# A change to a kernel

A Trainium2 kernel in raw Bass. Each change is traced through the code before it is run; then its result is given, and at the end why.

## The inputs

From the reference program:

~~~python
kernel_name = 'mk_decoder_preln_d4_seqx_r8_a0a6e4'
~~~

The reference program's inputs, by name, type and shape:

~~~text
x: float32 [16, 128, 128]
ctx_1024: float32 [16, 128, 128]
fside_SxS2_0: float32 [128, 128]
L0_attn_W_attn: float32 [128, 384]
L0_attn_W_proj: float32 [128, 128]
L0_xattn_ifgate_w: float32 [16, 384]
L0_xattn_ifgate_b: float32 [16]
L0_xattn_outnorm_w: float32 [128]
L0_ffn_w_gate: float32 [128, 8]
L0_ffn_w_noise: float32 [128, 8]
L0_ffn_Wd: float32 [8, 128, 64]
L0_ffn_bd: float32 [8, 64]
L0_ffn_Wu: float32 [8, 64, 128]
L0_ffn_bu: float32 [8, 128]
L1_attn_rotation_params: float32 [16, 8]
L1_attn_entangle_params: float32 [16, 8]
L1_xattn_ln_g: float32 [128]
L1_xattn_ln_b: float32 [128]
L1_xattn_cln_g: float32 [128]
L1_xattn_cln_b: float32 [128]
L1_xattn_Wq: float32 [128, 1024]
L1_xattn_Wkv: float32 [128, 128]
L1_xattn_Wo: float32 [1024, 128]
L1_xattn_Wff1: float32 [128, 1024]
L1_xattn_Wff2: float32 [512, 128]
L1_ffn_W1: float32 [512, 128]
L1_ffn_b1: float32 [512]
L1_ffn_W2: float32 [128, 512]
L1_ffn_b2: float32 [128]
L1_ffn_scale: float32 []
L2_attn_W_in: float32 [128, 512]
L2_attn_conv_w: float32 [256, 1, 4]
L2_attn_conv_b: float32 [256]
L2_attn_W_x: float32 [256, 96]
L2_attn_W_dt: float32 [64, 256]
L2_attn_b_dt: float32 [256]
L2_attn_A_log: float32 [256, 16]
L2_attn_D_param: float32 [256]
L2_attn_W_out: float32 [256, 128]
L2_xattn_W_q: float32 [128, 1024]
L2_xattn_W_k: float32 [128, 1024]
L2_xattn_W_v: float32 [128, 1024]
L2_xattn_W_out: float32 [1024, 128]
L2_xattn_b_out: float32 [128]
L2_ffn_w_gate: float32 [352, 128]
L2_ffn_w_up: float32 [352, 128]
L2_ffn_w_down: float32 [128, 352]
L3_attn_Wq: float32 [128, 512]
L3_attn_bq: float32 [512]
L3_attn_Wk: float32 [128, 512]
L3_attn_bk: float32 [512]
L3_attn_Wv: float32 [128, 512]
L3_attn_bv: float32 [512]
L3_attn_Wo: float32 [512, 128]
L3_attn_bo: float32 [128]
L3_attn_alpha: float32 [8, 64]
L3_attn_aug_param: float32 [1, 8, 64]
L3_attn_ln_scale: float32 [128]
L3_attn_ln_bias: float32 [128]
L3_xattn_w: float32 [1, 1, 128]
L3_xattn_u: float32 [1, 1, 128]
L3_ffn_gate_w: float32 [14, 128]
L3_ffn_w1: float32 [14, 128, 256]
L3_ffn_b1: float32 [14, 256]
L3_ffn_w2: float32 [14, 256, 128]
L3_ffn_b2: float32 [14, 128]
~~~

## The kernel

This version passes the check below. Parts that the changes do not touch are left out, as marked.

~~~python
from contextlib import ExitStack
import numpy as np
import concourse.bass as bass
from concourse import mybir
from concourse.alu_op_type import AluOpType as ALU
F32 = mybir.dt.float32
BF16 = mybir.dt.bfloat16
U32 = mybir.dt.uint32
I32 = mybir.dt.int32
ACT = mybir.ActivationFunctionType
AX = mybir.AxisListType
P = 128
# ... lines 13 to 15 left out
NQ = NB // QUAD
# ... lines 17 to 1091 left out
    LAST = NQ - 1
# ... lines 1093 to 1460 left out
def l0_mlstm_and_moe(nc, G):
# ... lines 1462 to 1468 left out
    with Scope(nc, G, "l0_mlstm") as s:
# ... lines 1470 to 1785 left out
        def _(dve):
# ... lines 1787 to 1813 left out
            def close(pair):
                out = hid[:, pair % 4, :, :, :]
                flat = out.rearrange("p b h d -> p b (h d)")
                dve.wait_ge(evened, pair + 1)
                x = G.x[:, 2 * pair:2 * pair + 2, :]
                nc.vector.tensor_tensor(x, x, flat, ALU.add).then_inc(added, 1)
                dve.wait_ge(added, pair + 1)
                for b in range(2 * pair, 2 * pair + 2):
                    link.note(nc.vector.bn_stats(G.st[:, b, :, :].rearrange("p a c -> p (a c)"), G.x[:, b, :]))
# ... lines 1823 to 1862 left out
            for b in range(NB):
# ... lines 1864 to 1881 left out
                if b >= 9 and b % 2 == 1:
                    close((b - 9) // 2)
# ... lines 1884 to 1900 left out
            close(PAIRS - 4)
            share(1)
            close(PAIRS - 3)
# ... lines 1904 to 1912 left out
            close(PAIRS - 2)
            share(2)
            close(PAIRS - 1)
# ... lines 1916 to 1980 left out
    LAST = NQ * NS - 1
# ... lines 1982 to 2394 left out
def l2_ffn_and_l3(nc, G):
# ... lines 2396 to 2399 left out
    LAST = NQ - 1
    with Scope(nc, G, "l23") as s:
# ... lines 2402 to 2465 left out
             "results_stored"))
        rows_loaded, fetched_set = ([s.sem(f"{n}_{k}") for k in range(2)] for n in ("rows_loaded", "fetched_set"))
        (x_evened, x_rounded, x_turned, x_copied, gu_made, gated, h_made, h_evened, h_rounded, h_turned, h_copied, f_made,
         f_added, rows_turned, w_turned, w_copied) = (s.sem(n) for n in (
             "x_evened", "x_rounded", "x_turned", "x_copied", "gu_made", "gated", "h_made", "h_evened", "h_rounded",
             "h_turned", "h_copied", "f_made", "f_added", "rows_turned", "w_turned",
             "w_copied"))
        (t_ready, t_scaled, t_normed0, t_normed1, t_turned, t_copied) = (
            s.sem(n) for n in ("t_ready", "t_scaled", "t_normed0", "t_normed1", "t_turned", "t_copied"))
        (own, blank, dec_set, q_made, q_set, qk_set, s_made, s_copied, s_turned, shifted, exped, p_set, p_turned, p_copied,
         v_made, p_made, v_set, fed_set, aug_set, prod_set, o_set, out_made, out_copied, keep_set, var_ready, rstd, applied, added) = (s.sem(n) for n in (
             "own", "blank", "dec_set", "q_made", "q_set", "qk_set", "s_made", "s_copied", "s_turned", "shifted", "exped", "p_set",
             "p_turned", "p_copied", "v_made", "p_made", "v_set", "fed_set", "aug_set", "prod_set", "o_set", "out_made",
             "out_copied", "keep_set", "var_ready", "rstd", "applied", "added"))
        (pool_own, r_ready, r_scaled, shift_set, r_set, r_added, m_ready, m_scaled, m_normed) = (
            s.sem(n) for n in ("pool_own", "r_ready", "r_scaled", "shift_set", "r_set", "r_added",
                               "m_ready", "m_scaled", "m_normed"))
        (m_turned, m_copied, rated, less_max, e_exped, gates_set, gates_turned, gates_copied, h1_made, gelued, y_made, summed,
         bias_made, biased, finished, stored) = (s.sem(n) for n in (
             "m_turned", "m_copied", "rated", "less_max", "e_exped", "gates_set", "gates_turned", "gates_copied", "h1_made",
             "gelued", "y_made", "summed", "bias_made", "biased", "finished", "stored"))
        G.stored = True
        Q_BANK, K_BANK, S_BANK, T_BANK, V_BANK, P_BANK, O_BANK = (0, 1), (2, 3), 4, 4, (0, 1), (2, 3), (4, 4, 5, 4)
        G_BANK, U_BANK, X_BANK, F_BANK, HT_BANK, N_BANK = (5, 4), (6, 7), 4, (2, 7, 7, 7), ((0, 1), (5, 6), (5, 6), (5, 6)), 0
        Y_BANK, M_BANK, B_BANK, R_BANK, H_BANK = (5, 4), 6, 7, (0, 1), (2, 3)
        LOADS, STORES = ((0, 4), (4, 12), (12, TILES)), ((0, 8), (8, 16), (16, TILES))
        tiles_in = lambda g: range(QUAD * g, min(QUAD * (g + 1), TILES))
        tiles_of_pair = lambda p: range(2 * p, min(2 * p + 2, TILES))
        first_pair = lambda gg: PAIRS * (gg // GROUPS) + 2 * (gg % GROUPS)
        last_pair = lambda gg: first_pair(gg) + (1 if gg % GROUPS < GROUPS - 1 else 0)
        group_of = lambda n: GROUPS * (n // PAIRS) + n % PAIRS // 2
        begun_at = {first_pair(gg): gg for gg in range(GROUPS * NQ)}
        ended_at = {last_pair(gg): gg for gg in range(GROUPS * NQ)}
        expert = lambda t: we["experts"][:, t * X:(t + 1) * X] if t < FIXED else chosen[:, t - FIXED, :]
        w1 = lambda t, c: expert(t)[:, c * P:(c + 1) * P]
        w2 = lambda t, c: expert(t)[:, EC * P + c * D:EC * P + (c + 1) * D]
        b1 = lambda t, c: expert(t)[:, EC * P + EC * D + c:EC * P + EC * D + c + 1]
        by_tiles = lambda a: a.rearrange("(t p) d -> p t d", p=P)
        block = s.block()
        quad = lambda q: slice(q * QUAD, (q + 1) * QUAD)
        blocks = lambda a: a.rearrange("p (n k) -> p n k", k=FP4)
        wgT, wuT = (G.pack["l2_mamba"][:, n * I:(n + 1) * I] for n in range(2))
        wdT = G.pack["l2_mamba"][:, 2 * I:2 * I + 3 * D].rearrange("p (c d) -> p c d", c=3)
        @block.sync
        def _(sp):
            every = G.aps["l3_moe"][:, E:E + E * X]
            def load_rows(q):
                sp.wait_ge(scattered, 16 * 2 * QUAD * (q + 1))
                after(sp, rows_up, GROUPS * (q - 1))
                if q == 0:
                    sp.wait_ge(o_set, CH * NQ)
                    sp.wait_ge(s_made, NQ)
                for lo, hi in LOADS:
                    sp.dma_start(rows[:, q % 2, lo:hi, :], by_tiles(sorted_in[q])[:, lo:hi, :]).then_inc(rows_loaded[lo > 0], 16)
            def load_chosen(q):
                sp.wait_ge(owners_set, q + 1)
                after(sp, y_made, PAIRS * q)
                numbers = [sp.alloc_register(f"owner_{q}_{m}") for m in range(MORE)]
                sp.reg_load(numbers, owners[0:1, q, :])
                for m in range(MORE):
                    e = sp.snap(numbers[m], min_val=0, max_val=E - 1)
                    sp.dma_start(chosen[:, m, :], every[:, bass.ds(e * X, X)]).then_inc(chosen_loaded, 16)
            def store_results(q, part):
                lo, hi = STORES[part]
                sp.wait_ge(y_copied, GROUPS * q + (hi + QUAD - 1) // QUAD)
                sp.dma_start(by_tiles(sorted_out[q])[:, lo:hi, :], results[:, lo:hi, :]).then_inc(results_stored, 16)
            def store(q):
                sp.wait_ge(finished, q + 1)
                sp.dma_start(G.out[:, quad(q), :], G.x[:, quad(q), :]).then_inc(stored, 16)
            lead.sync(sp)
            sp.wait_ge(blank, 1)
            for q in range(NQ):
                sp.dma_start(by_tiles(sorted_in[q]), nothing[:].unsqueeze(1).broadcast_to([P, TILES, D])).then_inc(empty, 16)
            load_rows(0)
            load_chosen(0)
            for q in range(NQ):
                store_results(q, 0)
                if q + 1 < NQ:
                    load_rows(q + 1)
                store_results(q, 1)
# ... lines 2546 to 2554 stand in the diff
            def turn_weights():
                for n, rows_of in enumerate((wf["wg"], wf["wu"])):
                    for c, (lo, rows) in enumerate(IC):
                        nc.tensor.transpose(G.ps[:, 4 + n, c * P:c * P + rows], rows_of[0:rows, c * P:(c + 1) * P],
                                            G.c["ident"][0:rows, 0:rows])
                for c, (lo, rows) in enumerate(IC):
                    mm = nc.tensor.transpose(G.ps[0:rows, 6, c * P:(c + 1) * P], wf["wd"][:, lo:lo + rows], G.c["ident"])
                mm.then_inc(w_turned, 1)
            def turn_wkv():
                for q in range(NQ):
                    for j in range(QUAD):
                        mm = nc.tensor.transpose(G.ps[:, q, j * P:(j + 1) * P], G.wkv[:, q * QUAD + j, :], G.c["ident"])
                    mm.then_inc(rows_turned, 1)
            def turn_x(f):
                pe.wait_ge(x_rounded, f + 1)
                after(pe, p_copied, f - 1)
                after(pe, h_made, QUAD * f)
                for j in range(QUAD):
                    mm = nc.tensor.transpose(G.ps[:, X_BANK, j * P:(j + 1) * P], xq[:, j * P:(j + 1) * P], G.c["ident"])
                mm.then_inc(x_turned, 1)
            def gate_up(f, j):
                pe.wait_ge(x_copied, f + 1)
                if j == 0:
                    after(pe, h_copied, QUAD * f)
                if j == 1:
                    after(pe, f_added, f)
                if j > 1:
                    pe.wait_ge(h_made, QUAD * f + j - 1)
                nc.tensor.matmul(G.ps[:, G_BANK[j % 2], 0:I], xqT[:, j * P:(j + 1) * P], wgT, start=True, stop=True)
                nc.tensor.matmul(G.ps[:, U_BANK[j % 2], 0:I], xqT[:, j * P:(j + 1) * P], wuT, start=True, stop=True).then_inc(gu_made, 1)
            def turn_hidden(f, j):
                pe.wait_ge(h_rounded, 2 * f + j // 2 + 1)
                after(pe, h_copied, QUAD * f + j - 1)
                for c, (lo, rows) in enumerate(IC):
                    mm = nc.tensor.transpose(G.ps[0:rows, HT_BANK[f][j % 2], c * P:(c + 1) * P], hid[:, j, lo:lo + rows], G.c["ident"])
                mm.then_inc(h_turned, 1)
            def down(f):
                turn_hidden(f, 0)
                for j in range(QUAD):
                    if j + 1 < QUAD:
                        turn_hidden(f, j + 1)
                    pe.wait_ge(h_copied, QUAD * f + j + 1)
                    for c, (lo, rows) in enumerate(IC):
                        mm = nc.tensor.matmul(G.ps[:, F_BANK[f], j * P:(j + 1) * P], hidT[0:rows, j % 2, c, :], wdT[0:rows, c, :], start=c == 0,
                                              stop=c == 2)
                    mm.then_inc(f_made, 1)
            def project(q, j):
                pe.wait_ge(o_set, CH * (q + 1))
                if j == 0:
                    pe.wait_ge(p_copied, q + 1)
                    pe.wait_ge(h_made, QUAD * min(q + 3, NQ))
                    if O_BANK[q] in HT_BANK[LAST]:
                        pe.wait_ge(h_copied, QUAD * NQ)
                    nc.tensor.matmul(G.ps[:, O_BANK[q], :], G.c["ones_row"], w["bo"].unsqueeze(1).broadcast_to([1, QUAD, D]), start=True,
                                     stop=False, skip_group_check=True)
                for c in range(CH):
                    mm = nc.tensor.matmul(G.ps[:, O_BANK[q], j * P:(j + 1) * P], o[:, c, j * P:(j + 1) * P],
                                          w["wo"][:, c * D:(c + 1) * D], start=False, stop=c == CH - 1, skip_group_check=True)
                if j == QUAD - 1:
                    mm.then_inc(out_made, 1)
            def turn_attended(q):
                pe.wait_ge(t_normed0, 2 * (q + 1))
                pe.wait_ge(t_normed1, 2 * (q + 1))
                after(pe, v_set, CH * q)
                for j in range(QUAD):
                    mm = nc.tensor.transpose(G.ps[:, N_BANK, j * P:(j + 1) * P], G.xn[:, q * QUAD + j, :], G.c["ident"])
                mm.then_inc(t_turned, 1)
            def queries_keys(q):
                pe.wait_ge(t_copied, q + 1)
                after(pe, fed_set, CH * q)
                for c in range(CH):
                    if c > 0 and 0 < q < LAST:
                        project(q - 1, c - 1)
                    after(pe, qk_set, CH * q + max(c - 1, 0))
                    nc.tensor.matmul(G.ps[:, Q_BANK[c % 2], :], w["wq"][:, c * P:(c + 1) * P], G.xnT[:, quad(q), :], start=True, stop=True)
                    nc.tensor.matmul(G.ps[:, K_BANK[c % 2], :], w["wk"][:, c * P:(c + 1) * P], G.xnT[:, quad(q), :], start=True, stop=True)\
                      .then_inc(q_made, 1)
                if 0 < q < LAST:
                    project(q - 1, QUAD - 1)
            def attend(q):
# ... lines 2635 to 2936 left out
        def _(dve):
# ... lines 2938 to 3127 left out
            def take_biases(q):
                dve.wait_ge(bias_made, q + 1)
                after(dve, scattered, 16 * 2 * QUAD * (q + 1))
                nc.vector.tensor_tensor(G.xn[:, quad(q), :], G.xn[:, quad(q), :], heads4(G.ps[:, B_BANK, :]), ALU.add).then_inc(biased, 1)
            def combine(q):
                dve.wait_ge(fetched_set[q % 2], 16 * 2 * QUAD * (q // 2 + 1))
                dve.wait_ge(biased, q + 1)
                for k in range(2):
                    for j in range(QUAD):
                        b = q * QUAD + j
                        nc.vector.scalar_tensor_tensor(G.xn[:, b, :], fetched[:, q % 2, k, j, :], weight[:, q, k, j:j + 1], G.xn[:, b, :],
                                                       ALU.mult, ALU.add).then_inc(summed, 1)
                    dve.wait_ge(summed, QUAD * (2 * q + k + 1))
            def close(q):
                link(nc.vector.tensor_scalar(G.xn[:, quad(q), :], G.xn[:, quad(q), :], 100.0, -100.0, ALU.min, ALU.max))
                nc.vector.tensor_tensor(G.x[:, quad(q), :], G.x[:, quad(q), :], G.xn[:, quad(q), :], ALU.add).then_inc(finished, 1)
# ... lines 3144 to 3180 left out
                if q == LAST:
                    received_here(0)
                subtract_top(q)
                if q == LAST:
                    below_max(0)
                if 0 < q < LAST:
                    stats(q - 1)
                shares(q)
                if f + 1 < NQ:
                    round_x(f + 1)
                if q == LAST:
                    best_two(0)
                    stats(q - 1)
                    place(0)
                if f == LAST:
                    add_down(f)
                scan(q, 0)
                if f == LAST:
                    normals(f)
                scan(q, 1)
                if q == LAST:
                    received_spreads(1)
                if f < LAST:
                    add_down(f)
                if f + 1 < NQ:
                    times_gate(f + 1, 0)
                scan(q, 2)
                if f < LAST:
                    normals(f)
                if f + 1 < NQ:
                    times_gate(f + 1, 1)
                scan(q, 3)
                if f + 1 < NQ:
                    times_gate(f + 1, 2)
                    times_gate(f + 1, 3)
                if q > 0:
                    apply(q - 1)
            received_here(1)
            weights_of(0)
            below_max(1)
            attended_spreads(2)
            copy_rows(0)
            copy_rows(1)
            best_two(1)
            place(1)
            weights_of(1)
            take_biases(0)
            for n in range(PAIRS * NQ):
                if n + 3 in begun_at:
                    copy_rows(begun_at[n + 3])
                if n == 2:
                    stats(LAST)
                if n == 5:
                    receive(2)
                    received_spreads(2)
                if n == 6:
                    apply(LAST)
                if n == 8:
                    received_here(2)
                    take_biases(1)
                if n == 11:
                    below_max(2)
                if n == 12:
                    attended_spreads(3)
                if n == 13:
                    best_two(2)
                if n == 15:
                    place(2)
                    weights_of(2)
                if n == 16:
                    receive(3)
                    received_spreads(3)
                if n == 18:
                    received_here(3)
                if n == 21:
                    below_max(3)
                if n == 22:
                    best_two(3)
                if n == 25:
                    place(3)
# ... lines 3261 to 3281 stand in the diff
            def scale_x_up(f):
                pool.wait_ge(x_evened, f + 1)
                after(pool, x_turned, f)
                nc.gpsimd.tensor_tensor(blocks(xq), blocks(x_scaled[:]), along(x_scale[:], [P, QT // FP4, FP4]), ALU.mult)\
                  .then_inc(x_rounded, 1)
            def scale_hidden_up(f):
                pool.wait_ge(h_evened, f)
                for half in range(2):
                    cols, n = slice(half * 2 * I, (half + 1) * 2 * I), 2 * I // FP4
                    scale = h_scale[:, half * n:(half + 1) * n]
                    nc.gpsimd.tensor_tensor(blocks(old[:, cols]), blocks(h_scaled[:, cols]), along(scale, [P, n, FP4]), ALU.mult)\
                      .then_inc(h_rounded, 1)
            def attended_normals(q):
                pool.wait_ge(t_ready, q + 1)
                scales(nc, pool, None, t_scaled, G, quad(q), 1e-5, False)
                pool.wait_ge(t_scaled, q + 1)
                for b in range(NB)[quad(q)][2:4]:
                    normal(nc.gpsimd, G, b).then_inc(t_normed1, 1)
            def add_aug(q, c):
                pool.wait_ge(prod_set, CH * q + c + 1)
                pool.wait_ge(aug_set, CH * q + c + 1)
                after(pool, out_made, q)
                nc.gpsimd.tensor_tensor(o[:, c, :], state[:, c % 2, :], aug[:, c, :], ALU.add).then_inc(o_set, 1)
            def out_scale(q):
                pool.wait_ge(var_ready, q + 1)
                nc.gpsimd.tensor_tensor(rs, ve, G.neg_half[:, 0:QUAD], ALU.pow).then_inc(rstd, 1)
            def add_out(q):
                mine, row = out[:, q % 2, :, :], lambda a: a.unsqueeze(1).broadcast_to([P, QUAD, D])
                pool.wait_ge(applied, QUAD * (q + 1))
                link(nc.gpsimd.tensor_tensor(mine, mine, row(w["ln_scale"]), ALU.mult))
                link(nc.gpsimd.tensor_tensor(mine, mine, row(w["ln_bias"]), ALU.add))
                nc.gpsimd.tensor_tensor(G.x[:, quad(q), :], G.x[:, quad(q), :], mine, ALU.add).then_inc(added, 1)
            def shifts(q):
                mine = shift[:, quad(q)]
                pool.wait_ge(r_ready, q + 1)
                scales(nc, pool, None, r_scaled, G, quad(q), 1e-5, False)
                pool.wait_ge(r_scaled, q + 1)
                link(nc.gpsimd.tensor_tensor(mine, G.mean[:, quad(q)], G.rs[:, quad(q)], ALU.mult))
                nc.gpsimd.tensor_scalar(mine, mine, -1.0, None, ALU.mult).then_inc(shift_set, 1)
            def receive(q):
                pool.wait_ge(r_set, q + 1)
                link(nc.gpsimd.tensor_tensor(r[:], r[:], G.wkv_rows[:, quad(q), :], ALU.mult))
                nc.gpsimd.tensor_tensor(G.x[:, quad(q), :], G.x[:, quad(q), :], r[:], ALU.add).then_inc(r_added, 1)
            def received_scales(q):
                pool.wait_ge(m_ready, q + 1)
                scales(nc, pool, None, m_scaled, G, quad(q), 1e-5, False)
            def scatter(q):
                pool.wait_ge(placed, q + 1)
                pool.wait_ge(m_normed, QUAD * (q + 1))
                if q == 0:
                    pool.wait_ge(empty, 16 * NQ)
                for k in range(2):
                    for j in range(QUAD):
                        nc.gpsimd.indirect_dma_start(sorted_in[q], bass.IndirectOffsetOnAxis(ap=places[:, q, k, j:j + 1], axis=0),
                                                     G.xn[:, q * QUAD + j, :], None).then_inc(scattered, 16)
            def fetch(q):
                pool.wait_ge(results_stored, 16 * len(STORES) * (q + 1))
                after(pool, summed, 2 * QUAD * (q - 1))
                for k in range(2):
                    for j in range(QUAD):
                        nc.gpsimd.indirect_dma_start(fetched[:, q % 2, k, j, :], None, sorted_out[q],
                                                     bass.IndirectOffsetOnAxis(ap=places[:, q, k, j:j + 1], axis=0)).then_inc(fetched_set[q % 2], 16)
            nc.gpsimd.memset(nothing[:], 0.0).then_inc(blank, 1)
            lead.rest.early(pool, nc.gpsimd, 1)
            nc.gpsimd.memset(all_ones[:], 1.0).then_inc(blank, 1)
            nc.gpsimd.memset(keep[:], 1.0).then_inc(blank, 1)
            nc.gpsimd.memset(probsT[:], 0.0).then_inc(blank, 1)
            nc.gpsimd.tensor_copy(spread3[:], full(G, "const", "sel_e")).then_inc(blank, 1)
            nc.gpsimd.tensor_scalar(upto[:], G.c["mask_kq"], -1.0, None, ALU.is_ge).then_inc(blank, 1)
            lead.rest.scales(pool)
            lead.rest.late(pool, nc.gpsimd, 1)
            scale_x_up(1)
            attended_normals(0)
            for q in range(NQ):
                f = q + 1
                if f < NQ:
                    scale_hidden_up(f)
                if q == LAST:
                    received_scales(0)
                if q > 1:
                    shifts(q - 2)
                if q == LAST:
                    receive(q - 2)
                if q > 0:
                    out_scale(q - 1)
                if f + 1 < NQ:
                    scale_x_up(f + 1)
                if f == LAST:
                    attended_normals(f)
                add_aug(q, 0)
                add_aug(q, 1)
                if q == LAST:
                    scatter(0)
                    received_scales(1)
                if f < LAST:
                    attended_normals(f)
                add_aug(q, 2)
                add_aug(q, 3)
                if f == LAST:
                    receive(0)
                if q > 0:
                    add_out(q - 1)
            shifts(2)
            scatter(1)
            out_scale(LAST)
            received_scales(2)
            add_out(LAST)
# ... lines 3389 to 3396 stand in the diff
def load(nc, G, aps, with_stats):
    s = Scope(nc, G, "load")
    begun = Ahead(nc, G, s, first=NB // 2) if with_stats else None
    exponent = s.sem("exponent")
    @G.first.sync
    def _(sp):
        half = NB // 2
        for n in range(2):
            sp.dma_start(G.x[:, n * half:(n + 1) * half, :], aps["x"][:, n * half:(n + 1) * half, :])\
              .then_inc(G.loaded[f"x{n}"], 16)
            group = ("const", "l0_attn")[n]
            sp.dma_start(G.pack[group], aps[group]).then_inc(G.loaded[group], 16)
    if not with_stats:
        return
    @G.first.vector
    def _(dve):
        for b in range(NB):
            if b % (NB // 2) == 0:
                dve.wait_ge(G.loaded[f"x{b // (NB // 2)}"], 16)
            if b == begun.first:
                begun.variances(dve)
            begun.stats(b)
        dve.wait_ge(begun.seen, NB)
    @G.first.gpsimd
    def _(pool):
        nc.gpsimd.memset(G.neg_half[:], -0.5).then_inc(exponent, 1)
        pool.wait_ge(exponent, 1)
        begun.scales(pool)
def load_rest(nc, G, sp):
    for group in LAYOUT:
        if group == "l0_mlstm":
            sp.dma_start(G.ctxT[:], G.aps["ctxT"]).then_inc(G.loaded["ctxT"], 16)
            sp.dma_start(G.ctx1, G.aps["ctx1"]).then_inc(G.loaded["ctx1"], 16)
        if group not in ("const", "l0_attn", "l3_moe"):
            sp.dma_start(G.pack[group], G.aps[group]).then_inc(G.loaded[group], 16)
def small_constants(nc, G, dve):
    dve.wait_ge(G.loaded["const"], 16)
    nc.vector.memset(G.ones[:], 1.0)
    nc.vector.tensor_copy(G.ident_bf[:], G.c["ident"])
    nc.vector.tensor_copy(G.rows3_bf[:], G.c["rows3"])
    nc.vector.tensor_copy(G.mask_kq_bf[:], G.c["mask_kq"])
    return nc.vector.tensor_copy(G.mask_qk_bf[:], G.c["mask_qk"])
def store(nc, G, out):
    with Scope(nc, G, "store") as s:
        stored = s.sem("stored")
        block = s.block()
        @block.sync
        def _(sp):
            sp.dma_start(out, G.x[:]).then_inc(stored, 16)
            sp.wait_ge(stored, 16)
SUBLAYERS = [l0_attn, l0_mlstm_and_moe, l1_attn, l1_xattn, l1_ffn_and_l2_mamba, l2_xattn, l2_ffn_and_l3]
class State:
    def __init__(self):
        self.pack, self.w, self.loaded, self.spent, self.cleared, self.started = {}, {}, {}, [], [], False
        self.begun, self.stored = None, False
def program(nc, aps, out, sublayers=None):
    stack = ExitStack()
    with stack:
        G = State()
        def sb(name, shape, dt=F32):
            return stack.enter_context(nc.sbuf_tensor(name, shape, dt))
        G.x = sb("x", [P, NB, D])
        G.xn = sb("xn", [P, NB, D])
        G.xnT = sb("xnT", [P, NB, P])
        G.ctxT = sb("ctxT", [P, NB, P])
        G.ctx1_flat = sb("ctx1", [P, NB * 8 * 17 + 16])
        G.ctx1 = G.ctx1_flat[:, 0:NB * 8 * 17].rearrange("p (b k) -> p b k", b=NB)
        G.odd_at = G.ctx1_flat[:, 0:TOK]
        G.wkv = sb("wkv", [P, NB, P])
        G.wkv_rows = G.ctxT
        G.aps, G.out = aps, out
        G.st = sb("st", [P, NB, 2, 3])
        G.spread = sb("spread", [P, 3, NB])
        G.mean, G.rs, G.rs2, G.var, G.neg_half = (sb(name, [P, NB]) for name in ("mean", "rs", "rs2", "var", "neg_half"))
        G.ones = sb("ones", [P, 512])
        G.ident_bf = sb("ident_bf", [P, P], BF16)
        G.rows3_bf = sb("rows3_bf", [P, 32], BF16)
        G.mask_qk_bf = sb("mask_qk_bf", [P, P], BF16)
        G.mask_kq_bf = sb("mask_kq_bf", [P, P], BF16)
        for name in ("x0", "x1", "ctxT", "ctx1", *LAYOUT):
# ... lines 3477 to 3497 left out
        if not G.stored:
            store(nc, G, out)
# ... lines 3500 to 3601 left out
~~~

## The check

Each version is built for the chip and then run in the instruction-level simulator with its race detector on. The run must end, and the outputs must be finite and agree with the reference within bounds. A version can fail by a data race, a semaphore race, a deadlock, NaN or inf, wrong values, a read of memory that it has not written, or a refusal by the build. The simulator fills memory that was never written with NaN and refuses most reads of bytes that still belong to an earlier tile.

## Change 1, to the kernel above

~~~diff
--- before.py
+++ after.py
@@ -2546,9 +2546,8 @@
                 store_results(q, 2)
                 if q + 1 < NQ:
                     load_chosen(q + 1)
-                if q > 0:
-                    store(q - 1)
-            store(LAST)
+            for q in range(NQ):
+                store(q)
             sp.wait_ge(stored, 16 * NQ)
         @block.tensor
         def _(pe):
@@ -3261,21 +3260,16 @@
                     weights_of(3)
                 if n == 26:
                     take_biases(2)
-                if n == 28:
+                if n == 33:
+                    take_biases(3)
+                if n == 41:
                     combine(0)
                     close(0)
-                if n == 33:
-                    take_biases(3)
-                if n == 36:
-                    combine(1)
-                    close(1)
-                if n == 42:
-                    combine(2)
-                    close(2)
                 if n in ended_at:
                     copy_y(ended_at[n])
-            combine(LAST)
-            close(LAST)
+            for q in range(1, NQ):
+                combine(q)
+                close(q)
         @block.gpsimd
         def _(pool):
             link = Link(pool, pool_own)
@@ -3389,8 +3383,8 @@
             shifts(LAST)
             received_scales(3)
             scatter(2)
+            scatter(3)
             fetch(0)
-            scatter(3)
             fetch(1)
             fetch(2)
             fetch(3)
~~~

### Trace

1. The diff, hunk by hunk.
- Sync: `store(q - 1)` leaves the q loop. All four `store(q)` now follow the loop. Touched: `finished`, `stored`, `G.x`, `G.out`.
- Vector: `combine(0); close(0)` moves from n = 28 to n = 41. Quads 1, 2 and 3 move from n = 36, n = 42 and the tail to the tail alone. `take_biases(3)` stays at n = 33. Touched: `fetched`, `summed`, `G.xn`, `G.x`, `finished`.
- GpSimd: `scatter(3)` moves ahead of `fetch(0)`. Touched: `scattered`, `sorted_in[3]`, `places`, `fetched_set`.

2. Sizes. `load` fixes four quads of four blocks by its use in `LAST = NQ - 1` and `weights_of(3)`. The values of TILES, PAIRS and GROUPS are in lines left out. `STORES` reaches past 16 and the old loop had to reach n = 42 for `combine(2)`. PAIRS = 11 and GROUPS = 6 fit this and `last_pair`, giving n = 0..43, so n = 41 is met once.

3. Does any quad lose its combination? Quad 0 runs at n = 41, and `range(1, NQ)` gives 1, 2, 3. Each runs once, in ascending order, so `summed` goes 8, 16, 24, 32. The internal wait `QUAD * (2 * q + k + 1)` asks 4, 8, then 12, 16, up to 32. `finished` reaches 1..4 in the order that `store` expects.

4. Can GpSimd and Vector block each other? GpSimd now runs `scatter(2)`, `scatter(3)`, `fetch(0)`, `fetch(1)`, `fetch(2)`, `fetch(3)`.
- `scatter(3)` asks `placed` 4 and `m_normed` 16. `place(3)` is at n = 25, long before n = 41, and `received_scales(3)` stands before it on GpSimd. The producer of `m_normed` is left out, but its input was already issued in the same order.
- `fetch(0)` asks `results_stored` 48, and `fetch(1)` asks 96. Their `after(pool, summed, ...)` counts are -8 and 0.
- `fetch(2)` asks `summed` 8, from `combine(0)` at n = 41, which needs only `fetch(0)` and `biased` 1.
- `fetch(3)` asks `summed` 16, from `combine(1)`, which needs `fetch(1)`; and `results_stored` 192, whose last `copy_y` lies inside the loop before the tail.
- `combine(2)` asks `fetched_set[0]` 256, given by `fetch(2)`. `combine(3)` asks `fetched_set[1]` 256, given by `fetch(3)`.
No cycle appears.

5. Can Vector stop before n = 25 for want of `scatter(3)`? Only quad 3 rows and `take_biases(3)` need `scattered` 512. Rows of quad 3 begin at pair 33, copied at n = 30. `scatter(3)` was released at n = 25, and no fetch stands before it now. This wait became easier.

6. Does the earlier `scatter(3)` let its increments meet a wait meant for `scatter(2)`? The waits for 384 are `load_rows(2)` on Sync and `take_biases(2)` at n = 26. The first group of quad 2 starts at pair 22, so its `copy_rows` runs at n = 19. That copy takes data that `load_rows(2)` issued only after 384, at a time when `scatter(3)` had not been released (`placed` 4 comes at n = 25). Thus 384 is filled by scatters 0..2 alone. The wait at n = 26 is already met. The old order also left `scatter(3)` unordered against that particular wait, and the value shows that it cannot be met falsely.

7. Does `scatter(3)` race on memory? It reads `G.xn` quad 3 after `m_normed` 16 and `places` after `placed` 4. It writes `sorted_in[3]`, zeroed before `empty` 64, which GpSimd waited for at q == 0. The next writer of `G.xn` quad 3 is `take_biases(3)`, with `after(dve, scattered, 512)`: 4 scatters × 8 DMAs × 16 = 512, the full count. The Trainium skill's DMA page says that only the full increment shows that data has landed, and the total meets this.

8. The removed waits on Sync. `store(0)` used to stand between `load_chosen(2)` and `store_results(2, 0)`, so everything from there on followed `finished` 1. What relied on it?
- `load_rows(3)` writes `rows[:, 1]`; `after(sp, rows_up, 12)` covers the twelve groups of quads 0 and 1.
- `load_chosen(3)` overwrites `chosen`; `after(sp, y_made, 33)` covers 33 pairs and `owners_set` 4 covers the numbers.
- `store_results(2, .)` reads `results` after `y_copied` 14, 16, 18 and writes `sorted_out[2]`, which no fetch has read.
None needs `finished`.

9. Could `load_rows(3)`, possibly earlier now, confuse `rows_loaded`? It follows `store_results(2, 0)`, hence `y_copied` 14, the end of pair 25. Vector at n = 25 issues `copy_rows(15)` before `copy_y(13)`; group 15 lies in the third load piece (tiles 12 up). So all three pieces of quad 2 have been consumed by a wait. `load_rows(2)` stands in exactly this relation to quad 1 with no `finished` gate before it, so the relation holds on its own counts.

10. `results_stored`: `fetch(0)` may now wait when stores of quads 1 or 2 have already counted. Could 48 be met without quad 0? Stores of quad 1 follow `copy_y` into the single `results` buffer; the guard inside `copy_y` is left out. Old `fetch(0)` was equally unordered with `store_results(1, .)`, and old `fetch(2)` with the first two parts of `store_results(3, .)`. Stores of quad 2 come behind those of quad 1 by the same unchanged guard. The printed lines show no new way to a false 48.

11. `fetched` slots. `fetch(2)` writes slot 0 after `summed` 8, so after `combine(0)` has read it; `fetch(3)` writes slot 1 after `summed` 16. `fetched_set[0]` cannot pass 128 before `combine(0)` has waited, nor `fetched_set[1]` before `combine(1)`. `biased` is 4 when the tail starts, since `take_biases(3)` ran at n = 33, so each quad has its bias before its sum.

12. The output. `store(q)` waits `finished` q + 1 and reads only quad q, while `close(q + 1)` writes the next quad; they are disjoint. `stored` counts 4 × 16 = 64 and the last wait asks 64. `close` keeps `link` between the clamp and the add, so the Vector read-after-write still has its semaphore, which the Trainium skill's VectorE page requires.

13. Weighing. All moved waits have producers that come earlier, and slot reuse is still counted. The riskiest new access is the earlier `scatter(3)` beside readers of `scattered`; `pool.wait_ge(placed, q + 1)` together with the n = 19 copy closes it. The change appears only to delay the combinations and stores, so a pass is expected; the left-out `copy_y` guard is the remaining doubt.

Verdict before the run: it passes the check (chance of passing: 90 in 100).

### Result

The version passed the check. It also gave the right result on a Trainium2 chip.

## Why change 1 passed

A near version deadlocked:

~~~text
DeadlockException: Deadlock detected!
simulate(): machine quiescent with 5 timeline(s) still parked — deadlock:
  Core 0: PE waits for SP, SP waits for DVE, DVE waits for PE.
  Core 0: PE is stuck at I-18237 (EventSemaphore, just before kernel.py:2733): l23_rows_loaded_0 (Sem175) is 48 and must be >= 64. SP I-16957 (DMACopy, kernel.py:2519) would add 16, but comes 3 instructions after I-16952, where SP is stuck.
  Core 0: SP is stuck at I-16952 (DMACopy, kernel.py:2534): l23_finished (Sem129) is 0 and must be >= 1. DVE I-20267 (TensorTensor, kernel.py:3143) would add 1, but comes 36 instructions after I-20215, where DVE is stuck; 3 more instructions would add to it.
[cut]
~~~

From that version to this one:

~~~diff
--- before.py
+++ after.py
@@ -2547,7 +2547,6 @@
                 if q + 1 < NQ:
                     load_chosen(q + 1)
-                if q > 0:
-                    store(q - 1)
-            store(LAST)
+            for q in range(NQ):
+                store(q)
             sp.wait_ge(stored, 16 * NQ)
         @block.tensor
~~~

The place most easily broken is the Sync queue. Vector now reaches `close(0)` only at `if n == 41:`, while quad 3's rows are first copied at n = 30 on the trace's inferred PAIRS = 11. By the message Vector waits for TensorE, and TensorE for the rows of `load_rows(3)`, issued by Sync in trip q = 2.

The line that keeps it right is `for q in range(NQ):` / `store(q)` after the loop. No `sp.wait_ge(finished, q + 1)` then stands before any load.

The near version kept `if q > 0:` / `store(q - 1)` inside the loop. Its `store(0)`, at the end of trip q = 1, waits for `finished` 1 ahead of `load_rows(3)`. The message agrees: `l23_rows_loaded_0` is 48, three quads at 16, and must be 64. SP I-16957 would add the fourth 16 but comes after I-16952, stuck with `finished` at 0. I-20267 would raise it, but Vector is stuck at I-20215, waiting for PE. The message cuts off what I-20215 awaits; it is likely quad 3's turned rows.

In the kernel before the change `if n == 28:` put `close(0)` ahead of n = 30, so the in-loop store was safe there. The deciding rule, that a wait holds all later instructions of its queue, comes from the code and the message.

The trace in hindsight. The forecast was right. Step 8 decided it: it checked Sync's work after the old `store(0)` and found "None needs `finished`". It treated those waits only as lost protection, though. No step asked whether delaying `close(0)` to n = 41 with the stores left in the loop would block `load_rows(3)`. Step 4's cycle search covered GpSimd and Vector only.

Step 2 is false in "`load` fixes four quads of four blocks by its use in `LAST = NQ - 1`": `load` only splits the blocks into two halves by `NB // 2`, and has no `LAST`. Its PAIRS = 11 and GROUPS = 6 are inferred, and steps 5, 6, 8 and 9 use them. Step 13's "only to delay the combinations and stores" is too narrow: `scatter(3)` moves ahead of `fetch(0)`, and `load_rows(3)` loses its `finished` gate.

Step 10 rested on the left-out `copy_y` guard, and step 4 partly on the left-out producer of `m_normed`; the simulator pass and the right chip result raise no fault there.

To carry over. When a producer is moved later on one engine, check every queue that waits for it: work placed behind that wait must not be what the producer's own queue needs first.
